# A change to a kernel

A Trainium2 kernel in raw Bass. Each change is traced through the code before it is run; then its result is given, and at the end why.

## The inputs

The reference program's inputs, by name, type and shape:

~~~text
x: float32 [384, 1024]
src: int32 [12288]
dst: int32 [12288]
edge_type_5: int32 [12288]
L0_gnn_edge_type_weights: float32 [4]
L0_gnn_wq: float32 [1024, 1024]
L0_gnn_bq: float32 [1024]
L0_gnn_wk: float32 [1024, 1024]
L0_gnn_bk: float32 [1024]
L0_gnn_wv: float32 [1024, 1024]
L0_gnn_bv: float32 [1024]
L0_gnn_wiq: float32 [1024, 1024]
L0_gnn_biq: float32 [1024]
L0_gnn_wik: float32 [1024, 1024]
L0_gnn_bik: float32 [1024]
L0_gnn_wiv: float32 [1024, 1024]
L0_gnn_biv: float32 [1024]
L0_gnn_wo: float32 [1024, 1024]
L0_gnn_bo: float32 [1024]
L0_mix_wq: float32 [1024, 1024]
L0_mix_wk: float32 [1024, 1024]
L0_mix_wv: float32 [1024, 1024]
L0_mix_wo: float32 [1024, 1024]
L0_mix_bo: float32 [1024]
L0_ffn_expert_sel: float32 [32, 1024]
L0_ffn_keys: float32 [32, 1024, 512]
L0_ffn_values: float32 [32, 512, 1024]
~~~

## The kernel

This version passes the check below. Parts that the changes do not touch are left out, as marked.

~~~python
from contextlib import ExitStack
import concourse.bass as bass
from concourse import mybir
F32 = mybir.dt.float32
FR = mybir.dt.float32r
F16 = mybir.dt.float16
BF = mybir.dt.bfloat16
I32 = mybir.dt.int32
U32 = mybir.dt.uint32
ACT = mybir.ActivationFunctionType
ALU = mybir.AluOpType
AX_X = mybir.AxisListType.X
P = 128
N = 384
NT = N // P
D = 1024
DC = D // P
H = 16
HD = D // H
E = 12288
EC = E // P
LAYERS = EC // 2
GROUPS = [0, 3, 1, 4, 2, 5]
GROUP = 16
FAR_EDGE = 1048576.0
NE = 32
ES = 512
EF = ES // P
TOPK = 4
HALF = 512
LANES = 64
SHARE = 32
WHOLE = NE // 2
FIXED = 8
LATE = NE - 4
SHARES_MAX = 44
TURNS_MAX = 1 + (SHARES_MAX + 3) // 4
SEATS = LATE + 4 * TURNS_MAX + 4
SLOTS = WHOLE + TURNS_MAX + 2
FAR = 4096.0
NOBODY = 2048.0
NEG = -1.0e30
EPS_LN = 1e-5
EPS_MIX = 1e-6
RAW = 4
SUB = 4
RING = 8
PTS = 4
PAIRS = H // 2
EARLY = 4
SPLIT_STEP = 8
STEPS = PAIRS * NT
XRING = 19
BLOCK = 4
LEAD = 3
BIAS_PIECES = 4
TABLE_AT = 6
GATE_PARTS = 3
MAGIC = 0x5F3759DF - 0x40000000 - 0x400000
PROJ = [("mq", "F"), ("mk", "T"), ("mv", "T"), ("v", "F"), ("mo", "T"), ("q", "F"), ("v2", "T"),
        ("k", "F"), ("q2", "F"), ("k2", "F"), ("o", "T")]
CHUNKS = 4 * len(PROJ)
SUBS = 2 * CHUNKS
COLS = ["bq", "bk", "bv", "biq", "bik"]
CONSTS_AT = [("ident", P), ("after", P), ("ones", P), ("pair", P), ("iota", N), ("layer", EC), ("own", 2 * NT), ("first", NE)]
N_CONST = 4
N_ROWS = 3
# ... lines 68 to 72 left out
    jobs, bank, signalled, sub, at = {}, 0, 0, 0, 0
# ... lines 74 to 93 left out
def gps_layer_kernel(nc, x, edges, etw, W, cols, rows, selT, keys, values, C, xt_dram, out):
# ... lines 95 to 97 left out
    with ctx:
        def sb(name, shape, dt):
            return ctx.enter_context(nc.sbuf_tensor(name, shape, dt))
        def sem(name):
            return ctx.enter_context(nc.semaphore(name))
        arena0 = (nc.sbuf_base + 31) // 32 * 32
        arena = sb("arena", [P, 3 * 6144 + 3 * 3072 + 32 + NT * N + D + 16 * D], F32)
        def at(name, shape, dt, off):
            return nc.alloc_sbuf_tensor_at(name, shape, dt, offset=arena0 + off)
        KB = 1024
        A0, A1, A2, F0, F1, F2 = 0, 24 * KB, 48 * KB, 72 * KB, 84 * KB, 96 * KB
        MASK = 108 * KB + 128
        BIV = MASK + NT * N * 4
        RAW_AT = BIV + 4 * KB
        WH_AT, WL_AT = RAW_AT + 32 * KB, RAW_AT + 48 * KB
# ... lines 113 to 144 left out
        at_place, before = list(range(XRING)), {}
# ... lines 146 to 149 left out
        late_table = F2 + 8 * KB
        xgT = [at(f"xgT{p}", [P, DC, P], F32, A2 + 16 * KB * (1 - p)) for p in range(2)]
        hT = [at(f"hT{p}", [P, EF, P], F32, (A2 + 20 * KB, late_table + 2 * KB)[p]) for p in range(2)]
        yh = at("yh", [P, 2, HALF], FR, A2 + 4 * KB)
        yl = at("yl", [P, 2, HALF], FR, A2 + 8 * KB)
        place = [at(f"place{p}", [P, N], FR, A2 + 12 * KB + 1536 * p) for p in range(2)]
        hsb = at("hsb", [P, ES], F32, A2 + 22 * KB)
        xt = at("xt", [P, NT, D], F32, F0)
        xtT = at("xtT", [P, DC, N], F32, A2 + 12 * KB)
        route = A2
        gates = at("gates", [P, NT, NE], F32, route)
# ... lines 161 to 174 left out
        tabf = at("tabf", [P, SLOTS], F32, late_table)
        tokf = at("tokf", [P, SLOTS], F32, late_table + 128)
        lane_less = at("lane_less", [P, LANES], F32, late_table + 3 * KB)
        rank01 = at("rank01", [P, NT, 2], F32, late_table + 3 * KB + 256)
        stack = at("stack", [P, NE], F32, late_table + 3 * KB + 384)
        parts = [at(f"parts{t}", [P, P], F32, late_table + 2 * KB + 512 * (t % 2)) for t in range(NT)]
        gate01 = at("gate01", [P, 1], F32, late_table + 3 * KB + 320)
        pair0 = at("pair0", [P, NT, P], F32, A2 + 20 * KB)
        m8 = at("m8", [P, NT, 8], F32, late_table + 256)
        pos = at("pos", [P, 4, NT * TOPK], F32, late_table + 384)
        gidx = at("gidx", [P, SLOTS], I32, late_table + 576)
        gate_rest = at("gate_rest", [P, 2, NT * TOPK], F32, late_table + 704)
        gate_bf = at("gate_bf", [P, NT * TOPK, GATE_PARTS], BF, late_table + 832)
# ... lines 188 to 202 left out
        plane = [nc.dram_tensor(f"plane{k}", (N * N, 1), F32).ap() for k in range(2)]
        key_dram = nc.dram_tensor("key_dram", (E, 1), F32).ap()
        plane_rows = [p.rearrange("(t p m) o -> p t (m o)", p=P, m=N) for p in plane]
        ident, after, ones = cst["ident"], cst["after"], cst["ones"]
# ... lines 207 to 225 left out
        banks = ctx.enter_context(nc.psum_tensor("ps", [P, 8, 512], F32))
        ps = [banks[:, b, :] for b in range(8)]
# ... lines 228 to 236 left out
        s_used = sem("s_used")
        s_bank = sem("s_bank")
        s_free = sem("s_free")
# ... lines 240 to 273 left out
        s_pto = sem("s_pto")
        s_pv = sem("s_pv")
        s_oh_hi = sem("s_oh_hi")
        s_o = sem("s_o")
        s_xt = sem("s_xt")
        s_xtt = sem("s_xtt")
        s_xtd = sem("s_xtd")
        s_r = sem("s_r")
        s_rv = sem("s_rv")
        s_xtc = sem("s_xtc")
        s_half = sem("s_half")
        s_zero = sem("s_zero")
        s_movable = sem("s_movable")
        s_gate = sem("s_gate")
# ... lines 288 to 290 left out
        s_pair0 = sem("s_pair0")
        s_rank01 = sem("s_rank01")
        s_stack = sem("s_stack")
        s_part = sem("s_part")
        s_parted = sem("s_parted")
        s_first = sem("s_first")
        s_gate0 = sem("s_gate0")
        s_in = sem("s_in")
        s_1s = sem("s_1s")
        s_ra = sem("s_ra")
        s_slots = sem("s_slots")
        s_seat = sem("s_seat")
        s_seats = sem("s_seats")
# ... lines 304 to 311 left out
        s_yh = sem("s_yh")
        s_yl = sem("s_yl")
# ... lines 314 to 320 left out
        def nth_split(s):
            return s + 1
        def unit_masked(u):
            return jobs["k21"]["first"] + u + 1 if u < EARLY else att_free + u + 1
        def normed_by_act(u):
            return u % (2 * NT) == 2 * NT - 1
        elu_banks = []
        def head_rows(side):
            return slice(HD * side, HD * side + HD)
        def exps(act, u):
            act.wait_ge(s_free, unit_masked(u))
            if u >= RING:
                act.wait_ge(s_t, u - RING + 1)
            nc.scalar.activation(pr[:, u % RING, :], sm[:, u % RING, :], ACT.Exp, scale=-1.0, bias=mx[:, 1, u:u + 1],
                                 accum_out=mx[:, 2, u:u + 1]).then_inc(s_e, 1)
        def attention_act(act, split_out):
            def normed(u):
                act.wait_ge(s_rv_a, u // 2 + 1)
                nc.scalar.activation(pr[:, u % RING, :], pr[:, u % RING, :], ACT.Copy, scale=mx[:, 3, u:u + 1]).then_inc(s_pa, 1)
            def turned_even(i):
                hp, n = i // NT, i % NT
                act.wait_ge(s_t, 2 * i + 1)
                if hp >= 2:
                    act.wait_ge(s_pv, hp - 1)
                nc.scalar.activation(pT[:, 2 * (hp % 2), :, n * P:(n + 1) * P],
                                     ps[4 + 2 * i % 3][:, 0:N].rearrange("p (c n) -> p c n", n=P), ACT.Copy).then_inc(s_pt, 1)
            def pair_hi(hp):
                act.wait_ge(s_pv, hp + 1)
                nc.scalar.activation(mbh[:, hp, :], ps[7][:, 0:N], ACT.Copy).then_inc(s_oh_hi, 1)
            for i in range(STEPS + 6):
                if 0 <= i - 3 < STEPS:
# ... lines 352 to 361 left out
        def edge_values(link):
            typ = ef[:, 2, :]
            link(nc.vector.tensor_scalar(code[:, :], typ, 0.0, w4[:, 4, 0:1], ALU.is_equal, ALU.mult))
            for k in range(1, 4):
                link(nc.vector.tensor_scalar(junk[:, 0:EC], typ, float(k), w4[:, 4, k:k + 1], ALU.is_equal, ALU.mult))
                link(nc.vector.tensor_tensor(code[:, :], code[:, :], junk[:, 0:EC], ALU.add))
        def masked(dve, u):
            dve.wait_ge(s_s, u + 1)
            if u >= RING:
                dve.wait_ge(s_e, u - RING + 1)
            nc.vector.tensor_tensor_reduce(out=sm[:, u % RING, :], in0=ps[u % 4][:, 0:N], in1=mask[:, u // 2 % NT, :], scale=-float(HD) ** -0.5,
                                           scalar=3.0e38, op0=ALU.add, op1=ALU.min, accum_out=mx[:, 1, u:u + 1])\
                .then_inc(s_free, 1)
        def inverse(dve, i):
            dve.wait_ge(s_e, 2 * i + 2)
            nc.vector.reciprocal(mx[:, 3, 2 * i:2 * i + 2], mx[:, 2, 2 * i:2 * i + 2]).then_inc(s_rv_a, 1)
        def attention_dve(dve, split_out):
            def turned_odd(i):
                hp, n = i // NT, i % NT
                dve.wait_ge(s_t, 2 * i + 2)
                if hp >= 2:
                    dve.wait_ge(s_pv, hp - 1)
                nc.vector.tensor_copy(pT[:, 2 * (hp % 2) + 1, :, n * P:(n + 1) * P],
                                      ps[4 + (2 * i + 1) % 3][:, 0:N].rearrange("p (c n) -> p c n", n=P)).then_inc(s_pto, 1)
            def pair_lo(hp):
                dve.wait_ge(s_oh_hi, hp + 1)
                nc.vector.tensor_tensor(mbl[:, hp, :], ps[7][:, 0:N], mbh[:, hp, :].bitcast(F32), ALU.subtract).then_inc(s_o, 1)
            for i in range(STEPS + 6):
                if EARLY // 2 <= i < STEPS:
# ... lines 391 to 401 left out
        def attention_pool(pool):
            for i in range(STEPS):
                pool.wait_ge(s_rv_a, i + 1)
                for u in (2 * i, 2 * i + 1):
                    if normed_by_act(u):
                        continue
                    nc.gpsimd.tensor_scalar(pr[:, u % RING, :], pr[:, u % RING, :], mx[:, 3, u:u + 1], None, ALU.mult).then_inc(s_p, 1)
# ... lines 409 to 422 left out
            def turn(u):
                if normed_by_act(u):
                    pe.wait_ge(s_pa, u // (2 * NT) + 1)
                else:
                    pe.wait_ge(s_p, u + 1 - u // (2 * NT))
                if u >= 3:
                    pe.wait_ge((s_pto, s_pt)[u % 2], (u - 1) // 2)
                for c in range(NT):
                    last = nc.tensor.transpose(ps[4 + u % 3][:, c * P:(c + 1) * P], pr[:, u % RING, c * P:(c + 1) * P], ident[:, :])
                last.then_inc(s_t, 1)
            def values_of(hp):
                pe.wait_ge(s_pt, NT * hp + NT)
                pe.wait_ge(s_pto, NT * hp + NT)
                if hp >= 1:
                    pe.wait_ge(s_o, hp)
                for c in range(NT):
                    for side in range(2):
                        h = 2 * hp + side
                        last = nc.tensor.matmul(ps[7][head_rows(side), 0:N], v2[:, c, h * HD:(h + 1) * HD], pT[:, h % PTS, c, :],
                                                start=(c == 0), stop=(c == NT - 1))
                last.then_inc(s_pv, 1)
# ... lines 444 to 463 left out
        def bank_filled(eng, j, b):
            if b == j["banks"] - 1 and j["sub_end"] > j["sub"]:
                eng.wait_ge(s_used, j["sub_end"])
            else:
                eng.wait_ge(s_bank, j["signals"] + b + 1)
        def split_early(name):
            k = order.index(name)
            return k + 1 == len(order) or jobs[order[k + 1]]["kind"] is not None
        def load_done(c):
            return 16 * (c // RAW + 1)
        def ring_landed(c, j):
            return 16 * (loads_before[c] + 1) + 16 * j
        def spent(c):
            return before[c] // 2 + 1
        def keys_at(s):
            return 8 * s - 4 if s >= 2 else 8 * s
        def values_at(s):
            return 8 * s + 8 if s == 1 or 2 <= s < WHOLE - 1 else 4 if s == 0 else 8 * WHOLE - 4
        put_banks, end_banks = (6, 7, 4, 5, 6, 7), (6, 7, 0, 1, 6, 7)
        share_keys, share_values = [8 * WHOLE - 20 + n for n in (0, 1, 8, 9)], [8 * WHOLE - 8 + n for n in (0, 1, 4, 5)]
        turn_banks, part_banks, logit_banks = [(3, 7), (0, 1), (2, 3)], (4, 7, 4), (5, 5, 7)
        o1_done = jobs["o1"]["first"] + att_units + 1
        @block.sync
        def _(sp):
            for t in range(NT):
                sp.dma_start(acc[:, t, :], x[t * P:(t + 1) * P, :]).then_inc(s_x[t], 16)
            sp.dma_start(ei[:, :, :], edges).then_inc(s_edges, 16)
# ... lines 491 to 499 left out
            def expert_chunks(src_ap, first_seat, c):
                e = [sp.value_load(slotx[0:1, q:q + 1], min_val=0, max_val=NE - 1) for q in (first_seat, first_seat + 1)]
                for half in range(2):
                    for side in range(2):
                        n = c + 2 * half + side
                        sp.wait_ge(s_spent, spent(n))
                        sp.dma_start(ring[at_place[n]], src_ap[bass.ds(e[side], 1), half].rearrange("a p k n -> p (a k) n"))\
                            .then_inc(s_ring[at_place[n]], 16)
            ahead = [src_ap[2 * s + side, half] for src_ap, s in ((keys, 0), (values, 0), (keys, 1), (keys, 2), (values, 1), (keys, 3))
                     for half in range(2) for side in range(2)]
            for c, chunk in enumerate(ahead):
# ... lines 511 to 513 left out
                    sp.wait_ge(s_t, 2 * STEPS)
                elif c == 7:
                    sp.wait_ge(s_pv, PAIRS)
                elif c in (11, 12):
                    sp.wait_ge(s_lo, nth_split(2 * (CHUNKS - RAW + c - 9) + 1))
                elif c == 17:
                    sp.wait_ge(s_first, 2)
                    sp.wait_ge(s_xtd, 16 * NT)
                elif c == 13:
                    sp.wait_ge(s_used, SUBS - 2)
                elif c == 15:
                    sp.wait_ge(s_used, SUBS)
                elif c >= XRING:
                    sp.wait_ge(s_spent, spent(c))
# ... lines 528 to 563 left out
        def _(pool):
# ... lines 565 to 570 left out
            def rows_of_keys(k):
                g = GROUP * GROUPS[k]
                pool.dma_start(key_rows[k % 3][:, :], key_dram[g * P:(g + GROUP) * P, :].rearrange("e o -> o e").to_broadcast([P, GROUP * P]))\
                    .then_inc(s_rowk[k % 3], 16)
# ... lines 575 to 623 left out
            def pool_wait(s, value):
                pool.wait_ge(s, value)
                pool.sem_inc(s_seen, 1)
            def gather(s, p, count):
                nc.gpsimd.tensor_copy(gcol[p][:, :], gidx[:, bass.ds(s, 1)]).then_inc(s_pch, 1)
                pool_wait(s_pch, count)
                nc.gpsimd.indirect_dma_start(xg, None, xt_dram, bass.IndirectOffsetOnAxis(gcol[p][:, :].bitcast(U32), 0),
                                             bounds_check=N - 1, oob_is_err=False).then_inc(s_g[p], 16)
            def row_out(t):
                pool.wait_ge(s_xt, (1, 2, 4)[t])
                pool.dma_start(xt_dram[t * P:(t + 1) * P, :], xt[:, t, :]).then_inc(s_xtd, 16)
            for t in range(2):
                row_out(t)
            pool.wait_ge(s_used, SUBS)
            nc.gpsimd.memset(small[:, 2, :], 0.0).then_inc(s_zero, 1)
            nc.gpsimd.tensor_scalar(small[:, 0, :], cst["iota"][:, 0:NE], FIXED - 0.5, None, ALU.is_ge).then_inc(s_movable, 1)
            nc.gpsimd.memset(xg, 0.0).then_inc(s_pch, 1)
            row_out(2)
            pool.wait_ge(s_pch, 1)
            pool.wait_ge(s_xtd, 16 * NT)
            pool.wait_ge(s_tab, 1)
            nc.gpsimd.indirect_dma_start(xg, None, xt_dram, bass.IndirectOffsetOnAxis(gidx[:, 1:2].bitcast(U32), 0),
                                         bounds_check=N - 1, oob_is_err=False).then_inc(s_g[1], 16)
            with pool.Fori(0, WHOLE // 2 - 1) as j:
                for p in range(2):
                    pool_wait(s_xT, 2 * j + p + 1)
# ... lines 650 to 660 left out
        def _(act):
            act.dma_start(call[:, 0:P], C["all"][:, 0:P]).then_inc(s_ident, 16)
            act.wait_ge(s_edges, 16)
            nc.scalar.activation(ef[:, 0:3, :], ei[:, :, :], ACT.Copy).then_inc(s_ef, 1)
            act.wait_ge(s_x[NT - 1], 16)
            act.dma_start(w4[:, 0, :], etw.to_broadcast([P, 4])).then_inc(s_const, 16)
# ... lines 667 to 671 left out
            def link(ins):
                chain[0] += 1
                ins.then_inc(s_ach, 1)
                act.wait_ge(s_ach, chain[0])
            def split(upto):
                for s in range(done[0], min(upto, SUBS)):
                    c = s // 2
                    act.wait_ge(s_load[c % RAW], load_done(c))
                    if s >= SUB:
                        act.wait_ge(s_used, s - SUB + 1)
                    nc.scalar.activation(wh[:, s % SUB], raw[:, c % RAW, 2 * (s % 2):2 * (s % 2) + 2, :], ACT.Copy)\
                        .then_inc(s_hi, 1)
                done[0] = max(done[0], min(upto, SUBS))
            def bank_of(j, b):
                return ps[4 * j["set"] + b]
# ... lines 687 to 690 left out
            act.wait_ge(s_keyt, 1)
            nc.scalar.activation(key_t[0:EC, :], ps[0][0:EC, 0:P], ACT.Copy).then_inc(s_keyc, 1)
            split(1)
            act.wait_ge(s_shift, 1)
            nc.scalar.activation(xn[:, NT - 1, 0:HALF], acc[:, NT - 1, 0:HALF], ACT.Identity, scale=mv2[:, NT - 1, 2:3],
                                 bias=mv2[:, NT - 1, 3:4]).then_inc(s_xn_a, 1)
            for name in order:
# ... lines 698 to 701 left out
                if name == "mq1":
                    act.wait_ge(s_spl, 1)
                    link(nc.scalar.activation(w4[:, 2, :], w4[:, 1, :], ACT.Exp, scale=-1.0))
                    nc.scalar.activation(w4[:, 3, :], w4[:, 2, :], ACT.Ln, bias=1.0).then_inc(s_ra, 1)
                if not name.startswith("xT"):
                    split(j["sub_end"] + LEAD + (1 if name == "mix2" else 0))
# ... lines 708 to 710 left out
                if name == "o1":
                    for to, what in ((after_h, after), (ones_h, ones), (iota_h, cst["iota"][:, 0:P])):
                        nc.scalar.activation(to, what, ACT.Copy).then_inc(s_half, 1)
                    nc.scalar.activation(rank_of_lane.rearrange("p (h a b) -> p h a b", h=P // SHARE, b=BLOCK),
                                         cst["iota"][:, 0:P].rearrange("p (h b a) -> p h a b", h=P // SHARE, b=BLOCK), ACT.Copy).then_inc(s_half, 1)
                oh_ = int(name[-1]) if name[-1].isdigit() else 0
                for b in range(j["banks"]):
# ... lines 718 to 723 left out
                    if base in ("xT", "mT"):
                        bank_filled(act, j, b)
                        if name == "mT0" and b == 0:
                            act.wait_ge(s_bias, BIAS_PIECES * (NT + 1))
                            act.wait_ge(s_init, 16 * 3 * NT)
                        nc.scalar.activation((xnh if base == "xT" else mbh)[:, 4 * oh_ + b, :], pb[:, 0:N], ACT.Copy).then_inc(s_ahi, 1)
                    elif base in into:
                        bank_filled(act, j, b)
# ... lines 732 to 736 left out
                    elif base in ("mq", "mk"):
# ... lines 738 to 742 left out
                        link(nc.scalar.activation(t, pb[:, 0:width], ACT.Relu, scale=-1.0))
                        nc.scalar.activation(t, t, ACT.Exp, scale=-1.0).then_inc(s_ahi, 1)
                        elu_banks.append(j["first"] + b)
            def turned_rows(t, half):
                act.wait_ge(s_xtt, 2 * t + half + 1)
                nc.scalar.activation(xtT[:, 4 * half:4 * half + 4, t * P:(t + 1) * P],
                                     ps[turn_banks[t][half]][:, :].rearrange("p (c t) -> p c t", t=P), ACT.Copy).then_inc(s_xtc, 1)
            def parts_out(t):
                act.wait_ge(s_part, t + 1)
                nc.scalar.activation(parts[t][:, :], ps[part_banks[t]][:, 0:P], ACT.Copy).then_inc(s_parted, 1)
            def gate_exp(t):
                act.wait_ge(s_r, t + 1)
                nc.scalar.activation(gates[:, t, :], ps[logit_banks[t]][:, NE * (t % 2):NE * (t % 2) + NE], ACT.Exp, scale=-1.0).then_inc(s_ra, 1)
            for half in range(2):
                turned_rows(0, half)
            turned_rows(1, 0)
            parts_out(0)
            turned_rows(1, 1)
            gate_exp(0)
            parts_out(1)
            gate_exp(1)
            turned_rows(2, 0)
            turned_rows(2, 1)
            parts_out(2)
            gate_exp(2)
            for half in range(2):
                act.wait_ge(s_first, half + 1)
                nc.scalar.activation(xgT[0][:, 4 * half:4 * half + 4, :], x_halves[half], ACT.Copy).then_inc(s_xa, 1)
            act.wait_ge(s_token, 1)
            act.wait_ge(s_in, 1)
            for t in range(NT):
                nc.scalar.activation(slot1h_h[:, t, :, :], inslot_h[:, t, :, :], ACT.Copy, scale=token[:, t:t + 1]).then_inc(s_1s, 1)
            def x_evict(s, p):
                act.wait_ge(s_xT, s)
                nc.scalar.activation(xgT[p][:, 0:4, :], x_halves[0], ACT.Copy).then_inc(s_xa, 1)
            def h_evict(s, gate=None, shared=False):
                if shared:
                    act.wait_ge(s_spent, 4 * s + 2)
                else:
                    act.wait_ge(s_spent, (2, 6)[s] if isinstance(s, int) and s < 2 else 4 * s)
                nc.scalar.activation(hsb[:, :], ps[0][:, :], ACT.Relu, scale=tabf[:, bass.ds(s, 1)] if gate is None else gate).then_inc(s_h, 1)
            def hT_evict(s, p):
                act.wait_ge(s_hT, s + 1)
                nc.scalar.activation(hT[p][:, :, :], ps[1][:, :].rearrange("p (c t) -> p c t", t=P), ACT.Copy).then_inc(s_he, 1)
            def y_hi(s, v, first=False, after_last=0):
                act.wait_ge(s_spent, 3 + v if first else 4 * s + 5 + v - after_last)
                if not first:
                    act.wait_ge(s_put, 6 * s - 3 + 3 * v)
                nc.scalar.activation(yh[:, v, :], ps[4 + v], ACT.Copy).then_inc(s_yh, 1)
            def act_slot(s, p, first=False, x_ahead=True):
                h_evict(s + 1)
                if x_ahead and not first:
                    x_evict(s + 2, p)
                hT_evict(s + 1, 1 - p)
                if x_ahead and first:
                    x_evict(s + 2, p)
                for v in range(2):
                    y_hi(s, v)
            act.wait_ge(s_first, 3)
            for side in range(2):
                half = slice(LANES * side, LANES * side + LANES)
                nc.scalar.activation(gate01[half, :], ps[1][half, 8 + side:9 + side], ACT.Copy).then_inc(s_gate0, 1)
            act.wait_ge(s_gate0, 2)
            h_evict(0, gate01[:, :])
            hT_evict(0, 0)
            act.wait_ge(s_slots, 1)
            y_hi(0, 0, first=True)
            act.wait_ge(s_gate, 1)
            y_hi(0, 1, first=True)
            x_evict(1, 1)
            act.wait_ge(s_gate, 2)
            h_evict(1)
            x_evict(2, 0)
# ... lines 816 to 832 left out
        def _(dve):
            chain = [0]
            def link(ins):
                chain[0] += 1
                ins.then_inc(s_dch, 1)
                dve.wait_ge(s_dch, chain[0])
            done = [0]
            units = [0]
            def same_keys(u):
                k, c = u // 4, u % 4
                if c == 0:
                    dve.wait_ge(s_rowk[k % 3], 16 * (k // 3 + 1))
                for q in range(4 * c, 4 * c + 4):
                    g = GROUP * GROUPS[k] + q
                    link(nc.vector.scalar_tensor_tensor(junk[:, :], key_rows[k % 3][:, q * P:(q + 1) * P], ef[:, 3, g:g + 1],
                                                        after[:, :], ALU.is_equal, ALU.mult, accum_out=dup[:, g:g + 1]))
                if c == 3:
                    gs = slice(GROUP * GROUPS[k], GROUP * GROUPS[k] + GROUP)
                    nc.vector.scalar_tensor_tensor(idx[:, gs], dup[:, gs], FAR_EDGE, ef[:, 3, gs], ALU.mult, ALU.add).then_inc(s_idx, 1)
            def split(upto):
                for s in range(done[0], min(upto, SUBS)):
                    dve.wait_ge(s_hi, nth_split(s))
                    nc.vector.tensor_tensor(wl[:, s % SUB], raw[:, (s // 2) % RAW, 2 * (s % 2):2 * (s % 2) + 2, :],
                                            wh[:, s % SUB].bitcast(F32), ALU.subtract).then_inc(s_lo, 1)
                    if s >= jobs["mq1"]["sub_end"]:
                        for u in range(units[0], min(units[0] + (2 if s == jobs["mk0"]["sub_end"] else 1), 4 * len(GROUPS))):
                            same_keys(u)
                            units[0] += 1
                done[0] = max(done[0], min(upto, SUBS))
            def row_stats(t, k):
                link(nc.vector.bn_stats(stats[:, t, k, :], acc[:, t, k * 512:(k + 1) * 512]))
            def norms(t0, t1, out_tile, done_sem, parts):
# ... lines 865 to 877 left out
                for t in range(t0, t1):
                    for k in range(parts):
                        cs = slice(k * width, (k + 1) * width)
                        nc.vector.tensor_scalar(out_tile[:, t, cs], acc[:, t, cs], mv2[:, t, 0:1], mv2[:, t, 2:3],
                                                ALU.subtract, ALU.mult).then_inc(done_sem, 1)
            for t in range(NT):
                dve.wait_ge(s_x[t], 16)
# ... lines 885 to 895 left out
            for t in range(NT - 1):
                nc.vector.tensor_scalar(xn[:, t, :], acc[:, t, :], mv2[:, t, 0:1], mv2[:, t, 2:3], ALU.subtract, ALU.mult).then_inc(s_xn, 1)
            nc.vector.tensor_scalar(xn[:, NT - 1, HALF:], acc[:, NT - 1, HALF:], mv2[:, NT - 1, 0:1], mv2[:, NT - 1, 2:3],
                                    ALU.subtract, ALU.mult).then_inc(s_xn, 1)
            def first_lo(kb, done_sem):
                dve.wait_ge(s_hi, nth_split(0))
                nc.vector.tensor_tensor(wl[:, 0, kb], raw[:, 0, kb, :], wh[:, 0, kb].bitcast(F32), ALU.subtract).then_inc(done_sem, 1)
            first_lo(0, s_lo_first)
            done[0] = 1
# ... lines 905 to 909 left out
            for name in order:
# ... lines 911 to 926 left out
                if name == "mk0":
                    dve.wait_ge(s_ra, 1)
                    link(nc.vector.tensor_scalar(diag[:, :], cst["own"][:, 0:NT], float(N + 1), None, ALU.mult))
                    link(nc.vector.scalar_tensor_tensor(w4[:, 4, :], w4[:, 0, :], 0.0, w4[:, 3, :], ALU.max, ALU.add))
# ... lines 931 to 1026 left out
            def step(ins):
                rv[0] += 1
                ins.then_inc(s_rv, 1)
            def steps_done():
                dve.wait_ge(s_rv, rv[0])
            def rlink(ins):
                step(ins)
                steps_done()
            iota = cst["iota"]
            def four(a, inner):
                return a.to_broadcast([P, NT, TOPK, inner])
            def sigmoid(t0, t1):
                dve.wait_ge(s_ra, t1 + 1)
                rlink(nc.vector.tensor_scalar(gates[:, t0:t1, :], gates[:, t0:t1, :], 1.0, None, ALU.add))
                rlink(nc.vector.reciprocal(gates[:, t0:t1, :], gates[:, t0:t1, :]))
                for t in range(t0, t1):
                    step(nc.vector.max(m8[:, t, :], gates[:, t, :]))
                steps_done()
            def choose(t0, t1):
                for t in range(t0, t1):
                    step(nc.vector.max_index(i8[:, t, :], m8[:, t, :], gates[:, t, :]))
                steps_done()
                rlink(nc.vector.tensor_copy(i8f[:, t0:t1, :], i8[:, t0:t1, :]))
                rlink(nc.vector.tensor_tensor(oh[:, t0:t1, :, :], iota[:, None, None, 0:NE].to_broadcast([P, t1 - t0, TOPK, NE]),
                                              i8f[:, t0:t1, 0:TOPK, None].to_broadcast([P, t1 - t0, TOPK, NE]), ALU.is_equal))
                nc.vector.tensor_reduce(member[:, t0:t1, :], oh[:, t0:t1, :, :].rearrange("p t k e -> p t e k"), AX_X, ALU.max).then_inc(s_mem, t1 - t0)
            def lanes_of_pair0(t0, t1, made):
                dve.wait_ge(s_rank01, made)
                rlink(nc.vector.scalar_tensor_tensor(rank01[:, t0:t1, :], member[:, t0:t1, 0:2], -float(LANES),
                                                     ps[1][:, 2 * t0:2 * t1].rearrange("p (t h) -> p t h", h=2), ALU.mult, ALU.add))
                nc.vector.tensor_tensor(pair0[:, t0:t1, :].rearrange("p t (h r) -> p t h r", r=LANES),
                                        lane_less[:, None, None, :].to_broadcast([P, t1 - t0, 2, LANES]),
                                        rank01[:, t0:t1, :, None].to_broadcast([P, t1 - t0, 2, LANES]), ALU.is_equal).then_inc(s_pair0, 1)
            sigmoid(0, 2)
            choose(0, 2)
# ... lines 1062 to 1072 left out
            def tiles(row):
                return row[:, None, :].to_broadcast([P, NT, NE])
# ... lines 1075 to 1136 left out
            rlink(nc.vector.tensor_copy(part[0], top))
            rlink(nc.vector.tensor_tensor(rest[0], top, part[0], ALU.subtract))
            rlink(nc.vector.tensor_copy(part[1], rest[0]))
            rlink(nc.vector.tensor_tensor(rest[1], rest[0], part[1], ALU.subtract))
            rlink(nc.vector.tensor_copy(part[2], rest[1]))
            rlink(nc.vector.tensor_scalar(slots[:, :], mores[:, NE - 1:NE], 7.0, None, ALU.add))
            dve.wait_ge(s_first, 3)
            dve.wait_ge(s_seats, 1)
            rlink(nc.vector.tensor_scalar(slotx[:, :], ps[7][:, 0:SEATS], float(NE - 1), None, ALU.min))
            nc.vector.tensor_single_scalar(slots[:, :], slots[:, :], 2, ALU.logical_shift_right).then_inc(s_slots, 1)
            dve.wait_ge(s_tab, 2)
            dve.wait_ge(s_xtd, 16 * NT)
            nc.vector.tensor_tensor(gate_parts[:, :, :, :],
                                    inslot_h.rearrange("p t k s -> p (t k) s")[:, :, None, :].to_broadcast([P, NT * TOPK, GATE_PARTS, SLOTS]),
                                    gate_bf[:, :, :, None].to_broadcast([P, NT * TOPK, GATE_PARTS, SLOTS]), ALU.mult).then_inc(s_gate, 1)
            dve.wait_ge(s_slots, 1)
            def x_evict(s, p):
                dve.wait_ge(s_xT, s)
                nc.vector.tensor_copy(xgT[p][:, 4:8, :], x_halves[1]).then_inc(s_xd, 1)
            def place_of(s, p):
                nc.vector.tensor_scalar(place[p][:, :], iota[:, :], tokf[:, bass.ds(s, 1)], None, ALU.is_equal).then_inc(s_place, 1)
            def y_lo(s, v):
                dve.wait_ge(s_yh, 2 * s + v + 1)
                nc.vector.tensor_tensor(yl[:, v, :], ps[4 + v], yh[:, v, :].bitcast(F32), ALU.subtract).then_inc(s_yl, 1)
            def y_add(s, g, bank):
                dve.wait_ge(s_put, 6 * s + g + 1)
                rows_of = acc[:, g % NT, g // NT * HALF:(g // NT + 1) * HALF]
                nc.vector.tensor_tensor(rows_of, ps[bank], rows_of, ALU.add).then_inc(s_add, 1)
            def dve_slot(s, p, x_ahead=True, adds=True):
                if adds:
                    for g in range(6):
                        y_add(s - 1, g, put_banks[g])
                if x_ahead:
                    x_evict(s + 2, p)
                place_of(s, p)
                for v in range(2):
                    y_lo(s, v)
            dve.wait_ge(s_r, NT + 4)
            nc.vector.tensor_reduce(tabf[:, :], ps[6][:, 0:GATE_PARTS * SLOTS].rearrange("p (r s) -> p s r", s=SLOTS), AX_X, ALU.add)\
                .then_inc(s_gate, 1)
            place_of(0, 0)
            y_lo(0, 0)
# ... lines 1179 to 1200 left out
        def _(pe):
            def mm3(o, ah, al, bh_, bl_, start, stop):
                nc.tensor.matmul(o, ah, bh_, start=start, stop=False)
                nc.tensor.matmul(o, ah, bl_, start=False, stop=False)
                return nc.tensor.matmul(o, al, bh_, start=False, stop=stop)
            def keep_turning(count):
                for _ in range(count):
                    nc.tensor.transpose(ps[7][:, 0:P], ident, ident)
            def keep_warm(count):
                for _ in range(count):
                    nc.tensor.matmul(ps[0][:, :], ones_h, after_h[:, None, :].to_broadcast([P, 4, P]), start=True, stop=True)
# ... lines 1212 to 1232 left out
            def mix_tile(t):
                j = jobs[f"mix{t}"]
                if t == 0:
                    pe.wait_ge(s_free, end["lin"])
                else:
                    pe.wait_ge(s_free, end[f"mix{t - 1}"])
                for c in range(DC):
                    to = ps[4 * j["set"] + c // 3]
                    last = nc.tensor.matmul(to[:, (c % 3) * (P + 2):(c % 3 + 1) * (P + 2)], mq[:, c, t * P:(t + 1) * P],
                                            kvks[:, c, :], start=True, stop=True)
                    if c % 3 == 2 or c == DC - 1:
                        last.then_inc(s_bank, 1)
# ... lines 1245 to 1254 left out
                    def turn_x(t, o):
                        return nc.tensor.transpose(ps[o][:, t * P:(t + 1) * P], xn[:, t, o * P:(o + 1) * P], ident)
# ... lines 1257 to 1356 left out
            def turn_rows(t, half):
                for b in range(4):
                    last = nc.tensor.transpose(ps[turn_banks[t][half]][:, b * P:(b + 1) * P], xt[:, t, (4 * half + b) * P:(4 * half + b + 1) * P],
                                               ident[:, :])
                last.then_inc(s_xtt, 1)
            def logit_parts(t):
                for c in range(0, DC, 4):
                    pe.wait_ge(s_xtc, 2 * t + c // 4 + 1)
                    for q in range(4):
                        last = nc.tensor.matmul(ps[part_banks[t]][NE * q:NE * q + NE, 0:P], sel[:, c + q, :], xtT[:, c + q, t * P:(t + 1) * P],
                                                start=(c == 0), stop=(c == DC - 4))
                last.then_inc(s_part, 1)
            def logits(t):
                pe.wait_ge(s_parted, t + 1)
                pe.wait_ge(s_stack, 1)
                col0 = NE * (t % 2)
                nc.tensor.matmul(ps[logit_banks[t]][:, col0:col0 + NE], parts[t][:, :], stack[:, :], start=True, stop=True).then_inc(s_r, 1)
            pe.wait_ge(s_free, o1_done)
            for t in range(2):
                pe.wait_ge(s_xt, t + 1)
                for half in range(2):
                    turn_rows(t, half)
            pe.wait_ge(s_free, o1_done + 1)
            logit_parts(0)
            logits(0)
            logit_parts(1)
            pe.wait_ge(s_ra, 2)
            logits(1)
            pe.wait_ge(s_half, 3)
            keep_warm(2)
            pe.wait_ge(s_xt, NT)
            turn_rows(2, 0)
            pe.wait_ge(s_xt, NT + 1)
            turn_rows(2, 1)
            logit_parts(2)
            pe.wait_ge(s_mem, 2)
            nc.tensor.matmul(ps[1][:, 0:2], after_h, member[:, 0, 0:2], start=True, stop=True)
            nc.tensor.matmul(ps[1][:, 2:4], ones_h, member[:, 0, 0:2], start=True, stop=False)
            nc.tensor.matmul(ps[1][:, 2:4], after_h, member[:, 1, 0:2], start=False, stop=True).then_inc(s_rank01, 1)
            logits(2)
            keep_warm(2)
            zero_h = small[:, 2, :].bitcast(F16)
            pe.wait_ge(s_zero, 1)
            for half in range(2):
                nc.tensor.matmul(x_halves[half][:, :, :], ones_h, zero_h[:, None, :].to_broadcast([P, 8, HD]), start=True, stop=False)
            def tokens_of_pair0(t):
                for c in range(DC):
                    last = nc.tensor.matmul(x_halves[c // 4][:, c % 4, :], xt[:, t, c * P:(c + 1) * P], pair0[:, t, :],
                                            start=False, stop=(t == NT - 1 and c % 4 == 3))
                    if t == NT - 1 and c % 4 == 3:
                        last.then_inc(s_first, 1)
            pe.wait_ge(s_pair0, 1)
            tokens_of_pair0(0)
            pe.wait_ge(s_mem, NT)
            for t, counted in ((0, ones_h), (1, ones_h), (2, after_h)):
                last = nc.tensor.matmul(ps[1][:, 4:6], counted, member[:, t, 0:2], start=(t == 0), stop=(t == NT - 1))
            last.then_inc(s_rank01, 1)
            for t in range(NT):
# ... lines 1415 to 1418 left out
                last = nc.tensor.matmul(ps[7][:, t * NE:NT * NE], ones_h, member[:, t - 1, None, :].to_broadcast([P, NT - t, NE]),
                                        start=False, stop=(t == NT - 1))
            last.then_inc(s_r, 1)
            tokens_of_pair0(1)
            pe.wait_ge(s_pair0, 2)
            tokens_of_pair0(2)
            for t in range(NT):
                last = nc.tensor.matmul(ps[1][:, 8:10], pair0[:, t, :], gates[:, t, 0:2], start=(t == 0), stop=(t == NT - 1))
            last.then_inc(s_first, 1)
            def token_table():
                for q in range(NT * TOPK):
                    if q % TOPK == 0:
                        pe.wait_ge(s_1s, q // TOPK + 1)
                        pe.wait_ge(s_1h, q // TOPK + 1)
                    last = nc.tensor.matmul(ps[5][:, 0:SLOTS], lane1h_h[:, q, :], slot1h_h[:, q // TOPK, q % TOPK, :],
                                            start=(q == 0), stop=(q == NT * TOPK - 1))
                last.then_inc(s_r, 1)
            def seats_row():
                pe.wait_ge(s_seat, 2)
                for k in range(2):
                    last = nc.tensor.matmul(ps[7][:, 0:SEATS], expert_of[:, k:k + 1].to_broadcast([P, P]), ident[:, 0:SEATS],
                                            start=(k == 0), stop=(k == 1))
                last.then_inc(s_seats, 1)
            def gate_table():
                pe.wait_ge(s_gate, 1)
                for q in range(NT * TOPK):
                    last = nc.tensor.matmul(ps[6][:, 0:GATE_PARTS * SLOTS], lane1h_h[:, q, :], gate_parts[:, q, :, :].rearrange("p r s -> p (r s)"),
                                            start=(q == 0), stop=(q == NT * TOPK - 1))
                last.then_inc(s_r, 1)
            def two_experts(c, to, what, k, kc, first, fin):
                for side in range(2):
                    half = slice(LANES * side, LANES * side + LANES)
                    if kc == 0:
                        pe.wait_ge(s_ring[at_place[c + side]], ring_landed(c + side, 0))
                    last = nc.tensor.matmul(to[half, :], what[:, k, half], ring[at_place[c + side]][:, kc, :], start=first, stop=fin)
                if kc == 3:
                    last.then_inc(s_spent, 1)
            def shared(places, to, what, half, i, first, fin):
                for k in range(4):
                    for q in range(4):
                        n = places[q] + 2 * half
                        lanes = slice(SHARE * q, SHARE * q + SHARE)
                        if k == 0:
                            pe.wait_ge(s_ring[at_place[n]], ring_landed(n, i))
                        last = nc.tensor.matmul(to[lanes, :], what[:, k, lanes], ring[at_place[n]][:, k, :],
                                                start=(first and k == 0), stop=(fin and k == 3))
                last.then_inc(s_spent, 1)
# ... lines 1466 to 1479 left out
            def put(s, g, p, bank):
                v, t = g // NT, g % NT
                if g == 0:
                    pe.wait_ge(s_place, s + 1)
                if t == 0:
                    pe.wait_ge(s_yl, 2 * s + v + 1)
                to = place[p][:, t * P:(t + 1) * P]
                nc.tensor.matmul(ps[bank], to, yh[:, v, :], start=True, stop=False)
                nc.tensor.matmul(ps[bank], to, yl[:, v, :], start=False, stop=True).then_inc(s_put, 1)
            def put_block(s, p, where=put_banks, groups=range(6)):
                for g in groups:
                    if g in (0, 1) and (not isinstance(s, int) or s >= 1):
                        pe.wait_ge(s_add, 6 * s - 1 + g)
                    if g >= 4:
                        pe.wait_ge(s_add, 6 * s - 3 + g)
                    put(s, g, p, where[g])
# ... lines 1496 to 1510 left out
            def do_values(s, p, v):
                if v == 0:
                    pe.wait_ge(s_he, s + 1)
                if v == 1 and isinstance(s, int) and s == 0:
                    pe.wait_ge(s_tab, 2)
                if not isinstance(s, int) or s >= 1:
                    pe.wait_ge(s_add, 6 * s - 3 + v)
                for k in range(EF):
                    two_experts(values_at(s) + 2 * v, ps[4 + v], hT[p], k, k, k == 0, k == EF - 1)
            def x_T(s, p, landed):
                pe.wait_ge(s_g[p], landed)
                pe.wait_ge(s_xa, s + 1)
                if not isinstance(s, int) or s >= 2:
                    pe.wait_ge(s_xd, s - 1)
                for b in range(DC):
                    last = nc.tensor.transpose(ps[2 + b // 4][:, (b % 4) * P:(b % 4 + 1) * P], xg[:, b * P:(b + 1) * P], ident[:, :])
                last.then_inc(s_xT, 1)
            def h_T(s):
                pe.wait_ge(s_h, s + 1)
                if not isinstance(s, int) or s >= 1:
                    pe.wait_ge(s_he, s)
                for b in range(EF):
                    last = nc.tensor.transpose(ps[1][:, b * P:(b + 1) * P], hsb[:, b * P:(b + 1) * P], ident[:, :])
                last.then_inc(s_hT, 1)
            def pe_slot(s, p):
                do_keys(s + 1, 1 - p)
                if s == 1:
                    h_T(s + 1)
                else:
                    put_block(s - 1, 1 - p)
                x_T(s + 2, p, 16 * ((s + 3) // 2))
                if s >= 2:
                    h_T(s + 1)
                for v in range(2):
                    do_values(s, p, v)
# ... lines 1546 to 1568 left out
def kernel(**inputs):
# ... lines 1570 to 1575 left out
    def given(name, a):
        a = _np.ascontiguousarray(a)
        arrays["in_" + name] = a
        return nc.dram_tensor("in_" + name, a.shape, _mybir.dt.from_np(a.dtype), kind="ExternalInput").ap()
    a = {k: _np.asarray(v) for k, v in inputs.items()}
    def edge_layout(v):
        return v.reshape(EC, P).T
    def weight_layout(w):
        return w.T.reshape(2, 4, P, 2, HALF).transpose(3, 0, 2, 1, 4).reshape(4, P, 4, HALF)
# ... lines 1585 to 1587 left out
    W = {n: given("w_" + n, weight_layout(a[names[n]])) for n, _ in PROJ}
# ... lines 1589 to 1596 left out
    consts = {
        "ident": _np.eye(P), "after": p[None, :] > p[:, None], "ones": _np.ones((P, P)),
        "pair": (p[None, :] // HD) == (p[:, None] // HD), "iota": _np.tile(_np.arange(N), (P, 1)),
        "layer": _np.tile(4 * (_np.arange(EC) % LAYERS) + 32, (P, 1)), "own": _np.concatenate([tok, FAR - tok], axis=1),
        "first": _np.tile(P * _np.arange(NE), (P, 1)),
    }
    C = {"all": given("c_all", _np.concatenate([_np.asarray(consts[n]).astype(f4) for n, _ in CONSTS_AT], axis=1))}
    C["iotah"] = given("c_iotah", consts["iota"].astype(_np.float16))
    xt_dram = nc.dram_tensor("xt_dram", (N, D), F32).ap()
    out = nc.dram_tensor("out_dram", (N, D), F32, kind="ExternalOutput").ap()
# ... lines 1607 to 1612 left out
~~~

## The check

Each version is built for the chip and then run in the instruction-level simulator with its race detector on. The run must end, and the outputs must be finite and agree with the reference within bounds. A version can fail by a data race, a semaphore race, a deadlock, NaN or inf, wrong values, a read of memory that it has not written, or a refusal by the build. The simulator fills memory that was never written with NaN and refuses most reads of bytes that still belong to an earlier tile.

## Change 1, to the kernel above

~~~diff
--- before.py
+++ after.py
@@ -178,7 +178,6 @@
         rank01 = at("rank01", [P, NT, 2], F32, late_table + 3 * KB + 256)
         stack = at("stack", [P, NE], F32, late_table + 3 * KB + 384)
         parts = [at(f"parts{t}", [P, P], F32, late_table + 2 * KB + 512 * (t % 2)) for t in range(NT)]
-        gate01 = at("gate01", [P, 1], F32, late_table + 3 * KB + 320)
         pair0 = at("pair0", [P, NT, P], F32, A2 + 20 * KB)
         m8 = at("m8", [P, NT, 8], F32, late_table + 256)
         pos = at("pos", [P, 4, NT * TOPK], F32, late_table + 384)
@@ -277,7 +276,8 @@
         s_o = sem("s_o")
         s_xt = sem("s_xt")
         s_xtt = sem("s_xtt")
-        s_xtd = sem("s_xtd")
+        s_xtd = [sem(f"s_xtd{t}") for t in range(NT)]
+        s_rows01 = sem("s_rows01")
         s_r = sem("s_r")
         s_rv = sem("s_rv")
         s_xtc = sem("s_xtc")
@@ -294,7 +294,6 @@
         s_part = sem("s_part")
         s_parted = sem("s_parted")
         s_first = sem("s_first")
-        s_gate0 = sem("s_gate0")
         s_in = sem("s_in")
         s_1s = sem("s_1s")
         s_ra = sem("s_ra")
@@ -481,7 +480,7 @@
             return 8 * s + 8 if s == 1 or 2 <= s < WHOLE - 1 else 4 if s == 0 else 8 * WHOLE - 4
         put_banks, end_banks = (6, 7, 4, 5, 6, 7), (6, 7, 0, 1, 6, 7)
         share_keys, share_values = [8 * WHOLE - 20 + n for n in (0, 1, 8, 9)], [8 * WHOLE - 8 + n for n in (0, 1, 4, 5)]
-        turn_banks, part_banks, logit_banks = [(3, 7), (0, 1), (2, 3)], (4, 7, 4), (5, 5, 7)
+        turn_banks, part_banks, logit_banks = [(3, 7), (0, 1), (2, 3)], (4, 7, 4), (5, 6, 7)
         o1_done = jobs["o1"]["first"] + att_units + 1
         @block.sync
         def _(sp):
@@ -517,8 +516,12 @@
                 elif c in (11, 12):
                     sp.wait_ge(s_lo, nth_split(2 * (CHUNKS - RAW + c - 9) + 1))
                 elif c == 17:
+                    sp.wait_ge(s_rows01, 1)
+                    for t in range(2):
+                        sp.wait_ge(s_xtd[t], 16)
+                elif c == 18:
                     sp.wait_ge(s_first, 2)
-                    sp.wait_ge(s_xtd, 16 * NT)
+                    sp.wait_ge(s_xtd[2], 16)
                 elif c == 13:
                     sp.wait_ge(s_used, SUBS - 2)
                 elif c == 15:
@@ -631,7 +634,7 @@
                                              bounds_check=N - 1, oob_is_err=False).then_inc(s_g[p], 16)
             def row_out(t):
                 pool.wait_ge(s_xt, (1, 2, 4)[t])
-                pool.dma_start(xt_dram[t * P:(t + 1) * P, :], xt[:, t, :]).then_inc(s_xtd, 16)
+                pool.dma_start(xt_dram[t * P:(t + 1) * P, :], xt[:, t, :]).then_inc(s_xtd[t], 16)
             for t in range(2):
                 row_out(t)
             pool.wait_ge(s_used, SUBS)
@@ -640,7 +643,8 @@
             nc.gpsimd.memset(xg, 0.0).then_inc(s_pch, 1)
             row_out(2)
             pool.wait_ge(s_pch, 1)
-            pool.wait_ge(s_xtd, 16 * NT)
+            for t in range(NT):
+                pool.wait_ge(s_xtd[t], 16)
             pool.wait_ge(s_tab, 1)
             nc.gpsimd.indirect_dma_start(xg, None, xt_dram, bass.IndirectOffsetOnAxis(gidx[:, 1:2].bitcast(U32), 0),
                                          bounds_check=N - 1, oob_is_err=False).then_inc(s_g[1], 16)
@@ -756,10 +760,10 @@
             for half in range(2):
                 turned_rows(0, half)
             turned_rows(1, 0)
+            turned_rows(1, 1)
             parts_out(0)
-            turned_rows(1, 1)
+            parts_out(1)
             gate_exp(0)
-            parts_out(1)
             gate_exp(1)
             turned_rows(2, 0)
             turned_rows(2, 1)
@@ -788,7 +792,10 @@
                 act.wait_ge(s_spent, 3 + v if first else 4 * s + 5 + v - after_last)
                 if not first:
                     act.wait_ge(s_put, 6 * s - 3 + 3 * v)
-                nc.scalar.activation(yh[:, v, :], ps[4 + v], ACT.Copy).then_inc(s_yh, 1)
+                    nc.scalar.activation(yh[:, v, :], ps[4 + v], ACT.Copy).then_inc(s_yh, 1)
+                else:
+                    act.wait_ge(s_gate, 2)
+                    nc.scalar.activation(yh[:, v, :], ps[4 + v], ACT.Copy, scale=tabf[:, 0:1]).then_inc(s_yh, 1)
             def act_slot(s, p, first=False, x_ahead=True):
                 h_evict(s + 1)
                 if x_ahead and not first:
@@ -798,12 +805,7 @@
                     x_evict(s + 2, p)
                 for v in range(2):
                     y_hi(s, v)
-            act.wait_ge(s_first, 3)
-            for side in range(2):
-                half = slice(LANES * side, LANES * side + LANES)
-                nc.scalar.activation(gate01[half, :], ps[1][half, 8 + side:9 + side], ACT.Copy).then_inc(s_gate0, 1)
-            act.wait_ge(s_gate0, 2)
-            h_evict(0, gate01[:, :])
+            h_evict(0, 1.0)
             hT_evict(0, 0)
             act.wait_ge(s_slots, 1)
             y_hi(0, 0, first=True)
@@ -1140,12 +1142,10 @@
             rlink(nc.vector.tensor_tensor(rest[1], rest[0], part[1], ALU.subtract))
             rlink(nc.vector.tensor_copy(part[2], rest[1]))
             rlink(nc.vector.tensor_scalar(slots[:, :], mores[:, NE - 1:NE], 7.0, None, ALU.add))
-            dve.wait_ge(s_first, 3)
             dve.wait_ge(s_seats, 1)
             rlink(nc.vector.tensor_scalar(slotx[:, :], ps[7][:, 0:SEATS], float(NE - 1), None, ALU.min))
             nc.vector.tensor_single_scalar(slots[:, :], slots[:, :], 2, ALU.logical_shift_right).then_inc(s_slots, 1)
             dve.wait_ge(s_tab, 2)
-            dve.wait_ge(s_xtd, 16 * NT)
             nc.vector.tensor_tensor(gate_parts[:, :, :, :],
                                     inslot_h.rearrange("p t k s -> p (t k) s")[:, :, None, :].to_broadcast([P, NT * TOPK, GATE_PARTS, SLOTS]),
                                     gate_bf[:, :, :, None].to_broadcast([P, NT * TOPK, GATE_PARTS, SLOTS]), ALU.mult).then_inc(s_gate, 1)
@@ -1157,7 +1157,11 @@
                 nc.vector.tensor_scalar(place[p][:, :], iota[:, :], tokf[:, bass.ds(s, 1)], None, ALU.is_equal).then_inc(s_place, 1)
             def y_lo(s, v):
                 dve.wait_ge(s_yh, 2 * s + v + 1)
-                nc.vector.tensor_tensor(yl[:, v, :], ps[4 + v], yh[:, v, :].bitcast(F32), ALU.subtract).then_inc(s_yl, 1)
+                if isinstance(s, int) and s == 0:
+                    nc.vector.scalar_tensor_tensor(yl[:, v, :], ps[4 + v], tabf[:, 0:1], yh[:, v, :].bitcast(F32), ALU.mult, ALU.subtract)\
+                        .then_inc(s_yl, 1)
+                else:
+                    nc.vector.tensor_tensor(yl[:, v, :], ps[4 + v], yh[:, v, :].bitcast(F32), ALU.subtract).then_inc(s_yl, 1)
             def y_add(s, g, bank):
                 dve.wait_ge(s_put, 6 * s + g + 1)
                 rows_of = acc[:, g % NT, g // NT * HALF:(g // NT + 1) * HALF]
@@ -1378,9 +1382,8 @@
                     turn_rows(t, half)
             pe.wait_ge(s_free, o1_done + 1)
             logit_parts(0)
+            logit_parts(1)
             logits(0)
-            logit_parts(1)
-            pe.wait_ge(s_ra, 2)
             logits(1)
             pe.wait_ge(s_half, 3)
             keep_warm(2)
@@ -1394,17 +1397,19 @@
             nc.tensor.matmul(ps[1][:, 2:4], ones_h, member[:, 0, 0:2], start=True, stop=False)
             nc.tensor.matmul(ps[1][:, 2:4], after_h, member[:, 1, 0:2], start=False, stop=True).then_inc(s_rank01, 1)
             logits(2)
-            keep_warm(2)
             zero_h = small[:, 2, :].bitcast(F16)
             pe.wait_ge(s_zero, 1)
             for half in range(2):
                 nc.tensor.matmul(x_halves[half][:, :, :], ones_h, zero_h[:, None, :].to_broadcast([P, 8, HD]), start=True, stop=False)
+            keep_warm(1)
             def tokens_of_pair0(t):
                 for c in range(DC):
                     last = nc.tensor.matmul(x_halves[c // 4][:, c % 4, :], xt[:, t, c * P:(c + 1) * P], pair0[:, t, :],
                                             start=False, stop=(t == NT - 1 and c % 4 == 3))
                     if t == NT - 1 and c % 4 == 3:
                         last.then_inc(s_first, 1)
+                if t == 1:
+                    last.then_inc(s_rows01, 1)
             pe.wait_ge(s_pair0, 1)
             tokens_of_pair0(0)
             pe.wait_ge(s_mem, NT)
@@ -1422,9 +1427,6 @@
             tokens_of_pair0(1)
             pe.wait_ge(s_pair0, 2)
             tokens_of_pair0(2)
-            for t in range(NT):
-                last = nc.tensor.matmul(ps[1][:, 8:10], pair0[:, t, :], gates[:, t, 0:2], start=(t == 0), stop=(t == NT - 1))
-            last.then_inc(s_first, 1)
             def token_table():
                 for q in range(NT * TOPK):
                     if q % TOPK == 0:
~~~

### Trace

1. The hunks, in order.
   - `gate01` tile removed (late_table + 3 KB + 320).
   - `s_xtd` becomes three semaphores. `s_rows01` is added and `s_gate0` removed.
   - `logit_banks` goes from (5, 5, 7) to (5, 6, 7).
   - SP: chunk 17 waits for `s_rows01` and `s_xtd[0..1]`. Chunk 18 waits for `s_first` 2 and `s_xtd[2]`.
   - Pool: `row_out` increments `s_xtd[t]`, and the gather waits for all three.
   - ACT: `turned_rows(1, 1)` and `parts_out(1)` come earlier. `y_hi` for slot 0 scales by `tabf[:, 0:1]`. The `gate01` copies go, and `h_evict(0, 1.0)` replaces the gated one.
   - DVE: the waits on `s_first` 3 and `s_xtd` go. `y_lo` for s = 0 multiplies by `tabf[:, 0:1]`.
   - PE: `logit_parts(1)` comes before `logits(0)`, and the wait on `s_ra` 2 goes. `keep_warm` is shortened and moved. `s_rows01` is incremented at t = 1. The matmuls into `ps[1][:, 8:10]` go.

2. Does moving the gate keep the values? Before, hsb = relu(g·h) with a gate from a softplus-free sigmoid, so g > 0. After, hsb = relu(h), and each lane's y is multiplied by g. The row stays on its lane through `h_T` and `do_values`, so g·(relu(h)W) equals relu(g·h)W. `place_of(0, 0)` uses `tokf[:, 0]`, so column 0 of `tabf` follows the same lane numbering. An empty lane has zero tokens and a table sum of zero. The values agree up to rounding.

3. Is the split of y still consistent? `yh` is the rounded ps·tabf and `yl` is ps·tabf − yh, so the sum is the scaled y. The DVE operands are one PSUM tensor, one SBUF tensor and a [P, 1] fp32 scalar: a single PSUM tensor input, which the PSUM page of the Trainium skill allows. The ACT scale is a [P, 1] fp32 operand, and 1.0 in `h_evict` is an immediate.

4. Who writes `tabf` before those reads? The `tensor_reduce` into `tabf` increments `s_gate` to 2. ACT now has `act.wait_ge(s_gate, 2)` before both first copies. DVE reads `tabf` in `y_lo(0, 0)` after `s_yh` ≥ 1, which ACT only gives after `s_gate` 2. The same-engine read-after-write is therefore ordered through ACT.

5. Can the earlier wait on `s_gate` 2 close a cycle? DVE reaches the reduce through `s_seats`, `s_tab` 2 and `s_r` NT + 4, none of which is an ACT increment made after `y_hi(0, 0)`. `place_of(0, 0)` and `y_lo(0, 0)` come after the reduce. PE must issue `gate_table` before anything that needs `x_evict(1, 1)`. The place of the `gate_table()` call is left out, so this is not settled. The first `do_values` waits on ACT only for `s_he` 1, already given by `hT_evict(0, 0)`. No printed line closes a cycle.

6. The overwrite of route memory by `yh` (A2 + 4 KB to A2 + 8 KB) was guarded by `s_slots` and `s_gate` 1. Those waits remain, now followed by a stronger one, so this only tightens.

7. `s_first`: increments are now two, both in `tokens_of_pair0(2)` at c = 3 and c = 7. The printed waits use half + 1 (1, 2) and 2. Both printed waits for 3 are gone. `s_gate0` has no printed use left.

8. `s_rows01`: at t = 1 `last` is the c = 7 matmul. The tensor-engine page of the Trainium skill says matmuls complete in program order, so it covers tiles 0 and 1 of `xt`. One chunk is 4·512·4 = 8 KB and `xt` is 12 KB, at 4 KB a row tile. Chunk 17 then fits rows 0 and 1, and chunk 18 row 2, if their slots lie at F0 and F0 + 8 KB. The ring addresses are left out. Per-tile semaphores also avoid mixing the increments of two DMAs in flight.

9. DVE lost its wait on `s_xtd`. Does it write `xt` afterwards? It writes `gate_parts`, 12·3·30·2 = 2160 bytes, at an unprinted address. Ring slots 17 and 18 are loaded with no wait on `gate_table`, so `gate_parts` cannot share memory with them; if they cover `xt`, the removed wait guarded nothing. `s_first` 3 guarded the PE read of `gates`, which no longer exists, and PE's `xt` reads precede `seats_row` if that call follows `tokens_of_pair0(2)`. `xt_dram` is read only by the Pool gathers, after all three waits.

10. Router order. PE runs parts(0) in bank 4, parts(1) in bank 7, logits(0) in bank 5, logits(1) in bank 6 columns 32–63. ACT runs turned(1, 1), parts_out(0), parts_out(1), gate_exp(0), gate_exp(1). parts(1) needs `s_xtc` 4, which ACT gives before waiting on `s_part`. logits(0) needs `s_parted` 1 and gate_exp(0) needs `s_r` 1. Nothing waits in a ring. Bank 7 was emptied by `turned_rows(0, 1)`, `s_xtc` 2. parts(2) reuses bank 4 after `s_parted` 1, and logits(2) reuses bank 7 after `s_parted` 2. `parts[2]` overwrites `parts[0]` after `s_part` 3, behind logits(0).

11. Does dropping `s_ra` 2 expose a collision? gate_exp(0) reads bank 5 while PE writes bank 6, so different banks. Who held bank 6 before? PE waits for `s_free` at `o1_done` and `o1_done + 1`, two banks of o1. If o1 sits in banks 4, 5, 6, its third bank needs `o1_done + 2`, which is not waited for before logits(1). The set of o1 and the DVE order of its evictions are left out. `s_xt` 2 and `s_stack` 1 may follow the third eviction, or may not. This remains the main doubt.

12. Later use of bank 6: `gate_table` runs after `s_gate` 1, which DVE gives after `sigmoid(0, 2)` waited for `s_ra` 3, so gate_exp(1) has read the bank.

13. `keep_warm(1)` writes bank 0, emptied with `s_xtc` 3. The zeroing matmuls write `x_halves` after logit_parts(2) has waited for `s_xtc` 6, which also covers banks 2 and 3.

14. Weighing: the gate algebra, counts and printed buffers hold. The riskiest new access is the PE write of bank 6 in `logits(1)`. Its printed cover is `pe.wait_ge(s_xt, t + 1)` with `pe.wait_ge(s_free, o1_done + 1)`, which does not name the third bank. No printed line shows a failure, so a pass is the likelier forecast, with a race on bank 6 as the alternative.

Verdict before the run: it passes the check (chance of passing: 60 in 100).

### Result

The version failed with a data race.

~~~text
PsumBankConflict: PSUM bank conflict (core 0): PE WRITE(ps) and the earlier DVE READ(ps) both use PSUM bank 6, partitions 0-31, and nothing orders them: the earlier instruction is DVE instruction #540 and engine PE is only synchronized with DVE instructions through #539.
Prior Instruction I-4156 : DVE TensorTensor wait:S[s_used]>=88 out=[dt.float32@acc_set+2560:[[3072, 128], [1, 512]]] in=[dt.float32@ps_set+3072:[[4096, 128], [1, 512]], dt.float32@acc_set+2560:[[3072, 128], [1, 512]]] op=AluOpType.add  update:S[s_free]++1
Current Instruction I-7313 :  PE Matmult wait:S[s_stack]>=1 out=[dt.float32@ps_set+3104:[[4096, 128], [1, 32]]] in=[dt.float32@stack_124_set:[[32, 128], [1, 32]], dt.float32@parts1_126_set:[[128, 128], [1, 128]]] start_tensor_calc=True stop_tensor_calc=True tile_size=(128, 128) tile_position=(0, 0)  update:S[s_r]++1
~~~

## Trying a fix

Step 11 found it: `logits(1)` (PE I-7313) writes bank 6 columns 32–63, and nothing orders it after DVE #540's read of o1's third bank. PE knows only #539. A wait for `o1_done + 2`, #540's `s_free` increment, directly before `logits(1)` closes it.

~~~diff
--- before.py
+++ after.py
@@ -1385,4 +1385,5 @@
             logit_parts(1)
             logits(0)
+            pe.wait_ge(s_free, o1_done + 2)
             logits(1)
             pe.wait_ge(s_half, 3)
~~~

Bank 6 is 4 + 2, so #540 is o1's eviction b = 2 and its increment brings `s_free` to `o1_done + 2`. That eviction waits for `s_used` 88, work issued on PE earlier, so the new wait should close no cycle. The remaining risk is a second fault behind this one, chiefly the dropped DVE wait on `s_xtd` before `gate_parts`, whose address is left out. A pass is likelier. Chance of passing: 82 in 100.

The patched version passed the check.

The pass confirms that the added wait closes the reported race and that no fault appeared behind it; the patched version was not run on a chip. It cures the fault and keeps every line of the change. That `o1_done + 2` counts the last eviction rests on left-out lines, which the run bears out. The wait could also stand before `logits(0)`, holding that back too.

## Why change 1 failed

The rule, from the message and the PSUM page of the Trainium skill, is that two engines on one bank and quadrant must be ordered. Before the change both early logits went to bank 5, whose eviction `pe.wait_ge(s_free, o1_done + 1)` covers.

A chip would be harmed whenever the two overlap: that page gives `PSUM_COLLISION` and wrong reads. Even without overlap, an early matmul would replace columns that the residual add still needs.

The trace in hindsight. Step 11 found the place and the missing count, but left o1's bank set open, and step 14 forecast a pass although it granted that its "printed cover" does not name the third bank.

The printed code hints at the set. `pe.wait_ge(s_free, o1_done + 1)` stands after the turns into banks 3, 7, 0 and 1 and before bank 5's first write in `logits(0)`. With o1 in banks 0 to 2 it would come too late to guard the turn into bank 1. With banks 4, 5 and 6 it fits bank 5. This is a hint and no proof, since `pe.wait_ge(s_xt, t + 1)` also stands before that turn and the lines that increment `s_xt` are left out.

Step 12 cleared bank 6's next printed user, `gate_table`, behind `s_gate` 1. In the kernel before the change that is the first printed write to the bank after o1, and DVE gives `s_gate` 1 much later than the residual add. `logits(1)` moved the first printed write ahead of that cover, so the open count of step 11 should have decided the forecast.

To carry over. When a change moves a PSUM result to another bank, find each other engine's last access to that bank in the quadrants written, and count whether the writer's waits, direct or through another engine, reach it. Waits for the first banks of a multi-bank job do not by themselves cover its last one.
